# A change to a kernel

A Trainium2 kernel in raw Bass for eight cores. Each change is traced through the code before it is run; then its result is given, and at the end why.

## The inputs

From the reference program:

~~~python
kernel_name = 'mk_early_fusion_d1_tok_img1024_r4_94bd29'
~~~

The reference program's inputs, by name, type and shape, before any split over the cores:

~~~text
x: float32 [32, 3, 96, 96]
txt: float32 [32, 32, 256]
L0_tok_W: float32 [256, 768]
L0_tok_b: float32 [256]
L0_tok_pos_embd: float32 [1, 36, 256]
L0_attn_Wqkv: float32 [768, 256]
L0_attn_Wg: float32 [16, 256]
L0_attn_bg: float32 [16]
L0_attn_Wb: float32 [16, 256]
L0_attn_bb: float32 [16]
L0_attn_Wout: float32 [256, 256]
L0_ffn_router_w: float32 [256, 8]
L0_ffn_w1: float32 [8, 256, 256]
L0_ffn_w2: float32 [8, 256, 256]
L0_ffn_shared_gate_up: float32 [256, 512]
L0_ffn_shared_down: float32 [256, 256]
L0_ffn_shared_gate_w: float32 [256, 1]
~~~

## The kernel

This version passes the check below. Parts that the changes do not touch are left out, as marked.

~~~python
from contextlib import ExitStack
import concourse.bass as bass
from concourse import mybir
F32 = mybir.dt.float32
I32 = mybir.dt.int32
U32 = mybir.dt.uint32
ALU = mybir.AluOpType
ACT = mybir.ActivationFunctionType
AX = mybir.AxisListType
P = 128
CORES = 8
B_ALL = 32
B = B_ALL // CORES
D = 256
KD = D // P
H, DH = 16, 16
PATCHES, TXT = 36, 32
T = PATCHES + TXT
PD = 768
KP = PD // P
E = 8
F = 256
EPS_LN = 1e-5
EPS_N2 = 1e-24
STEPS = (PATCHES, TXT)
TILES = len(STEPS)
TOK = tuple(B * s for s in STEPS)
TOK_MAX = max(TOK)
PARTS = tuple(-(-t // P) for t in TOK)
DIMS = DH // KD
SUB = tuple(t // n for t, n in zip(TOK, PARTS))
C = 4
HALVES = 2
ROWS = DH // HALVES
LANES = B * H
assert HALVES * LANES == P
QUAD = H * HALVES
QUADS = P // QUAD
TURNS = ROWS // QUADS
CHUNKS = tuple(s // C for s in STEPS)
CHUNK0 = (0, CHUNKS[0])
KK = C * (C - 1) // 2
QK = C * (C + 1) // 2
MAGIC = 0x5F3759DF
NEWTON, ROOT_STEPS = 2 + 3 * 3, 1 + 3
KEYS_END, QUERIES_END = (NEWTON, NEWTON + ROOT_STEPS), (NEWTON + ROOT_STEPS,) * TILES
RSTD_BANK, GATE_BANK, PAIR_BANK, QK_BANK = (4, 6), (7, 7), (0, 0), (5, 7)
PAIRS_AT = (0, CHUNKS[0] * KK)
NORMS_AT = ((0, STEPS[0]), (2 * STEPS[0], 2 * STEPS[0] + STEPS[1]))
NORMS = 2 * sum(STEPS)
FIRST_NORMS = STEPS[0]
NORM_BANK = (6, 4)
LOGITS_BANK = (7, 0)
C_BIAS, C_POS = 0, KD
C_HEADS = C_POS + KD * PATCHES
C_IDENT = C_HEADS + QUAD
C_IOTA = C_IDENT + P
C_GATE = C_IOTA + E
CONSTS = C_GATE + 2
PIECES = 3
PIECE = KP // PIECES
UNITS = E + 2
UP_BANKS = 3
SUMS_AT = (9,)
FIRST_DOWN = (5, 0, 6, 1, 7, 2, 3, 4, E)
DOWN_BEFORE = 7
LATE_SUMS_BEHIND = 2
EARLY = (2, 4)
LAST_UP = (0, 1, 2, 3, 4, E, E + 1, 5, 6, 7)
# ... lines 70 to 75 stand in the diff
CELL_BANK = {(0, 0): 6, (0, 1): 1, (0, 2): 2, (1, 0): 5, (1, 1): 7}
CELL_GROUPS = tuple(CELL_BANK)
CELL_MOST = 512 // (2 * C * DH)
CELLS_AT = {(0, 2): (0, 1), (0, 5): (0, 2), (0, 8): (1, 0)}
LANE_DIMS = (((0, 6), (6, DIMS)), ((0, DIMS),))
LANES_DONE = tuple(sum(len(p) for p in LANE_DIMS[:i + 1]) for i in range(TILES))
KEY_BANK, QUERY_BANK, VALUE_BANK = ((1, 2), (3,)), ((1, 2), (1,)), 3
def group_no(i, grp):
    return sum(len(g) for g in GROUPS[:i]) + grp
def cell_end(i, grp):
    a, b = GROUPS[i][grp]
    return min(b, a + CELL_MOST)
def largest_group(solves):
    return max(GROUPS[i][grp][1] - GROUPS[i][grp][0] for i, grp in solves)
def group_of(i, c):
    return next(n for n, (a, b) in enumerate(GROUPS[i]) if a <= c < b)
SUMS = (((0, 4), (4, 7)), ((0, 3), (3, 6)))
HALVED = SUMS[1][-1][1]
SUM_END = tuple(g[-1][1] for g in SUMS)
SUM0 = (0, len(SUMS[0]))
READS = 2
OLAST0 = (0, CHUNKS[0] - SUM_END[0])
WARM_PIECE, WARM_MEAN = (9, 2, 3), 2
WARM_OUT, WARM_TURN, WARM_NORM = 10, 3, 5
POOL_AHEAD = 1
LANES_PLAN = (0, 3, 2, 0, 0, 0, 0, 0, 0)
PREPARE_PLAN = (1, 3, 3, 2, 2, 2, 1, 0, 3)
POOL_PLAN = (5, 1, 3, 1, 2, 2, 2, 0)
FILL_FROM = 3
POOL_CLEARED = 1 + 2 * TILES
POOL_WEIGHTS = 5
WEIGHTS_AT = ((4, 1), (5, 1), (6, 1))
OUTPUTS_AT = {}
def fused_block(nc, patches, txt, consts, w_patch, w_qkvg, w_out, w_router, w_up, w_down, w_shared_up,
                w_shared_down, outs):
    with ExitStack() as ctx:
        def sb(name, shape, dt=F32):
            return ctx.enter_context(nc.sbuf_tensor(name, shape, dt))
        def per_tile(name, shape_of, dt=F32):
            return [sb(f"{name}{i}", shape_of(i), dt) for i in range(TILES)]
        def sem(name):
            return ctx.enter_context(nc.semaphore(name))
        cst = sb("cst", [P, CONSTS])
        patch_room = sb("patch_room", [P, KP * (D + TOK[0])])
        wp = patch_room[:, 0:KP * D].rearrange("p (k d) -> p k d", k=KP)
        xin = patch_room[:, KP * D:].rearrange("p (k t) -> p k t", k=KP)
        wq_room = sb("wq_room", [P, KD * (3 * D + 2 * QUAD)])
        wq = wq_room[:].rearrange("p (k d) -> p k d", k=KD)
        wo = sb("wo", [P, TURNS, D])
        wo_mean = sb("wo_mean", [P, TURNS])
        wr = sb("wr", [P, KD, E + 1])
        wu = sb("wu", [P, E, KD, F])
        wd = sb("wd", [P, E, KD, D])
        wsu = sb("wsu", [P, KD, 2 * F])
        wsd = sb("wsd", [P, KD, D])
        mean_w = sb("mean_w", [P, P])
        half_gate = sb("half_gate", [P, 2])
        minus_half = sb("minus_half", [P, max(PARTS)])
        ident = cst[:, C_IDENT:C_IDENT + P]
        heads_of = cst[:, C_HEADS:C_IDENT]
        dims_of = sb("dims_of", [P, DIMS, QUAD])
        h = per_tile("h", lambda i: [P, KD, TOK[i]])
        h1 = per_tile("h1", lambda i: [P, KD, TOK[i]])
# ... lines 139 to 148 left out
        q_s, k_s, q_sq, k_sq = ([heads(n, i) for i in range(TILES)] for n in range(4))
        v_s = [heads(4, i, "p (k b t) -> p k b t") for i in range(TILES)]
# ... lines 151 to 159 left out
        key_norms = [inv[:, NORMS_AT[i][0]:NORMS_AT[i][0] + STEPS[i]] for i in range(TILES)]
        query_norms = [inv[:, NORMS_AT[i][1]:NORMS_AT[i][1] + STEPS[i]] for i in range(TILES)]
# ... lines 162 to 174 left out
        S = sb("S", [P, sum(CHUNKS), ROWS, DH])
# ... lines 176 to 201 left out
        comb = per_tile("comb", lambda i: [SUB[i], PARTS[i], E + 1])
        cb = wq_room[:, 0:(E + 1) * TOK[0]].rearrange("p (t e) -> p e t", e=E + 1)
        hs = [room[:, 0:(E + 1) * KD * TOK[i]].rearrange("p (e k t) -> p e k t", e=E + 1, k=KD)
              for i, room in enumerate((heads_room, patch_room))]
        hprod = per_tile("hprod", lambda i: [P, KD, TOK[i]])
        out_s = [sb("out_s0", [P, KD, TOK[0]]), sb("out_s1", [TOK[1], D])]
        comb_d = nc.dram_tensor("comb_d", [TOK[0], E + 1], F32).ap()
        bank = [ctx.enter_context(nc.psum_tensor(f"bank{n}", [P, 512], F32)) for n in range(8)]
# ... lines 210 to 242 left out
        out_stored = [sem(f"out_stored{i}") for i in range(TILES)]
        (pe_patch, pe_mean, pe_var, pe_rstd, pe_k, pe_q, pe_gate, pe_v, pe_klanes, pe_vlanes, pe_qlanes, pe_n2, pe_kk, pe_qk, pe_lane_rstd, pe_sums, pe_turned, pe_wout,
         pe_router, pe_up, pe_down, pe_last_down, pe_h1) = (
            sem(n) for n in ("pe_patch", "pe_mean", "pe_var", "pe_rstd", "pe_k", "pe_q", "pe_gate", "pe_v", "pe_klanes", "pe_vlanes",
                             "pe_qlanes", "pe_n2",
                             "pe_kk", "pe_qk", "pe_lane_rstd", "pe_sums", "pe_turned", "pe_wout", "pe_router", "pe_up", "pe_down",
                             "pe_last_down", "pe_h1"))
# ... lines 250 to 259 left out
        (dve_const, dve_h, dve_xc, dve_vare, dve_x2, dve_kkp, dve_n2, dve_z, dve_newton, dve_beta, dve_gi, dve_bgi,
         dve_first, dve_A, dve_xk, dve_solve, dve_X, dve_PQ, dve_prod, dve_w, dve_terms, dve_S, dve_o,
         dve_h1, dve_lg, dve_z9, dve_route, dve_comb, dve_hprod, dve_hw, dve_out, dve_scaled, dve_acc) = (
            sem(n) for n in ("dve_const", "dve_h", "dve_xc", "dve_vare", "dve_x2", "dve_kkp", "dve_n2", "dve_z",
                             "dve_newton", "dve_beta", "dve_gi", "dve_bgi", "dve_first", "dve_A", "dve_xk", "dve_solve",
                             "dve_X", "dve_PQ", "dve_prod", "dve_w", "dve_terms", "dve_S", "dve_o",
                             "dve_h1", "dve_lg", "dve_z9", "dve_route", "dve_comb", "dve_hprod", "dve_hw",
                             "dve_out", "dve_scaled", "dve_acc"))
        block = ctx.enter_context(nc.Block())
        def norm_no(phase, i):
            return phase * TILES + i
        def solves(eng, i, grp, at, counted, keys_done, product_done, done, room, pairs=None):
            a, b = GROUPS[i][grp]
            def keys():
                eng.wait_ge(k_in, LANES_DONE[i])
                eng.wait_ge(dve_first, i + 1)
                eng.tensor_tensor(X[i][:, a:b, :, ROWS:], kin[i].rearrange("p j (n c) -> p n c j", c=C)[:, a:b],
                                  first_k[i][:, a:b].unsqueeze(3).to_broadcast([P, b - a, C, DH]), ALU.mult)\
                   .then_inc(keys_done, 1)
            def product(s):
                left = C - 1 - s
                if s == 0:
                    eng.wait_ge(dve_A, (i + 1) * (C - 1))
                    eng.wait_ge(keys_done, at + 1)
                    eng.wait_ge(pool_xv, group_no(i, grp) + 1)
                    if pairs is not None:
                        eng.wait_ge(act_pairs, C - 1)
                if at or s:
                    eng.wait_ge(done, counted * (C - 1) + s)
                shape = [P, b - a, left, ROWS + DH]
                eng.tensor_tensor(room[:, 0:b - a, 0:left], X[i][:, a:b, s:s + 1].to_broadcast(shape),
                                  (A[i] if pairs is None else pairs)[:, a:b, s + 1:C, s].unsqueeze(3).to_broadcast(shape), ALU.mult)\
                   .then_inc(product_done, 1)
            def subtract(s):
                left = C - 1 - s
                eng.wait_ge(product_done, counted * (C - 1) + s + 1)
                eng.tensor_tensor(X[i][:, a:b, s + 1:C], X[i][:, a:b, s + 1:C], room[:, 0:b - a, 0:left],
                                  ALU.subtract).then_inc(done, 1)
            return [keys] + [part for s in range(C - 1) for part in (lambda s=s: product(s), lambda s=s: subtract(s))]
        def key_products(eng, i, done):
            eng.wait_ge(act_k, i + 1)
            k = k_s[i].rearrange("p b k (n c) -> p (b k) n c", c=C)
            out = kk_prod[i][:].rearrange("p b k n s -> p (b k) n s")
            for c in range(1, C):
                at = c * (c - 1) // 2
                eng.tensor_tensor(out[:, :, :, at:at + c],
                                  k[:, :, :, c:c + 1].to_broadcast([P, B * KD, CHUNKS[i], c]), k[:, :, :, 0:c],
                                  ALU.mult).then_inc(done, 1)
        @block.sync
        def _(sp):
            for n in range(PIECES):
                at = slice(n * PIECE, (n + 1) * PIECE)
                sp.dma_start(xin[:, at], patches[:, at]).then_inc(ld_patch[n], 16)
            sp.dma_start(wp[:, KP - 1:], w_patch[:, KP - 1:]).then_inc(ld_wpatch[PIECES - 1], 16)
            sp.dma_start(h[1][:], txt).then_inc(ld_txt, 16)
            sp.dma_start(wq[:, :, D:2 * D], w_qkvg[:, :, D:2 * D]).then_inc(ld_wk, 16)
            sp.wait_ge(pe_qk, TILES)
            sp.dma_start(wo[:], w_out).then_inc(ld_out, 16)
            sp.dma_start(wr[:], w_router).then_inc(ld_router, 16)
            sp.dma_start(wu[:], w_up).then_inc(ld_up, 16)
            sp.dma_start(wsu[:], w_shared_up).then_inc(ld_shared, 16)
            sp.dma_start(wsd[:], w_shared_down).then_inc(ld_shared, 16)
            sp.dma_start(wd[:], w_down).then_inc(ld_down, 16)
            sp.wait_ge(dve_comb, 1)
            sp.dma_start(comb_d.rearrange("(n s) e -> s n e", n=PARTS[0]), comb[0][:]).then_inc(comb_stored, 16)
            sp.wait_ge(pe_v, TILES)
# ... lines 326 to 339 stand in the diff
                for n, (l, r) in enumerate(pairs):
                    mm = pe.matmul(dst, l, r, start=(n == 0), stop=(n == len(pairs) - 1))
                if done is not None:
                    mm.then_inc(done, 1)
            def means(i):
                if i == 0:
                    pe.wait_ge(dve_h, 1)
                else:
                    pe.wait_ge(ld_txt, 16)
                matmuls(stats(0, i)[:, 0:TOK[i]], [(mean_w[:], h[i][:, d, :]) for d in range(KD)], pe_mean)
            def attended_means(i):
                matmuls(bank[4][:, 0:TOK[i]],
                        [(mean_w[:], h[i][:, d, :]) for d in range(KD)]
                        + [(wo_mean[:, n:n + 1].to_broadcast([P, P]), o_heads[i][:, n]) for n in range(TURNS)], pe_mean)
            def variances(phase, i):
                n, s = norm_no(phase, i), SUB[i]
                pe.wait_ge(act_sq, n + 1)
                for part in range(PARTS[i]):
                    matmuls(stats(phase, i)[0:s, VAR + part:VAR + part + 1],
                            [(sq[i][:, d, part * s:(part + 1) * s], mean_w[:, 0:1]) for d in range(KD)],
                            pe_var if part == PARTS[i] - 1 else None)
            def deviations(i):
                s = SUB[i]
                pe.wait_ge(pool_rstd, norm_no(1, i) + 1)
                for part in range(PARTS[i]):
                    matmuls(stats(1, i)[:, RSTD + part * s:RSTD + (part + 1) * s],
                            [(rstd[i][:, part:part + 1].to_broadcast([s, P]), ident[0:s, 0:s])],
                            pe_rstd if part == PARTS[i] - 1 else None)
            def by_lane(dst, pairs_of, done):
                for b in range(B):
                    matmuls(dst[b * QUAD:(b + 1) * QUAD], pairs_of(b), done if b == B - 1 else None)
            def lane_deviations(i):
                t, s = STEPS[i], SUB[i]
                def of(col):
                    def pairs(b):
                        part, first = divmod(b * t, s)
                        return [(col[:, part:part + 1].to_broadcast([s, QUAD]), ident[0:s, first:first + t])]
                    return pairs
                if i == 1:
                    pe.wait_ge(dve_n2, 1)
                pe.wait_ge(dve_vare, i + 1)
                by_lane(bank[RSTD_BANK[i]][:, t:2 * t], of(vare[i]), None)
                pe.wait_ge(pool_rstd, i + 1)
                by_lane(bank[RSTD_BANK[i]][:, 0:t], of(rstd[i]), pe_lane_rstd)
            def project(i, m, blk):
                t, first = TOK[i], m * D + blk * P
                if i == 0 and m == 0 and blk == 0:
                    pe.wait_ge(k_in, 1)
                if i >= 1 and blk == 0:
                    pe.wait_ge((act_qsq, act_ksq, v_in)[m], i)
                    if m == 1:
                        pe.wait_ge(k_in, LANES_DONE[0])
                if i == 0 and blk == 0:
                    pe.wait_ge((ld_wq, ld_wk, ld_wvg)[m], 16)
                matmuls(bank[1 + m][:, blk * t:(blk + 1) * t],
                        [(wq[:, d, first:first + P], xc[i][:, d, :]) for d in range(KD)],
                        (pe_q, pe_k, pe_v)[m] if blk == KD - 1 else None)
            def gates(i):
                t = STEPS[i]
                if i == 0:
                    pe.wait_ge(ld_wvg, 16)
                else:
                    pe.wait_ge(dve_z, 1)
                for m in range(2):
                    first = 3 * D + m * QUAD
# ... lines 405 to 409 left out
            def key_lanes(i, part):
# ... lines 411 to 415 left out
                else:
                    pe.wait_ge(act_k, TILES)
                    pe.wait_ge(v_in, TILES)
                dims_by_lane(i, part, KEY_BANK, k_s[i], pe_klanes)
            def query_lanes(i, part):
                if i == 0 and part == 0:
                    pe.wait_ge(act_qsq, TILES)
                elif i == 0:
                    pe.wait_ge(act_ksq, TILES)
                else:
                    pe.wait_ge(act_q, TILES)
# ... lines 427 to 458 left out
            def query_products(i):
                pe.wait_ge(pool_qkp, (i + 1) * C)
                if i == 0:
                    pe.wait_ge(dve_vare, TILES)
                else:
                    pe.wait_ge(dve_z, TILES)
# ... lines 465 to 509 left out
            def up(i, u, dst, x):
# ... lines 511 to 515 left out
                for f in range(KD):
                    cols = slice(f * P, (f + 1) * P)
                    shared = slice((u - E) * F + f * P, (u - E) * F + (f + 1) * P)
                    matmuls(dst[:, f * t:(f + 1) * t],
                            [(wu[:, u, d, cols] if u < E else wsu[:, d, shared], x[:, d, :]) for d in range(KD)],
                            pe_up if f == KD - 1 else None)
            def first_up(u):
                if u < UP_BANKS:
                    pe.wait_ge(dve_terms, CHUNKS[0])
                    pe.wait_ge((q_in, q_in, k_in)[u], LANES_DONE[1])
                else:
                    old = u - UP_BANKS
                    if old < EARLY[0]:
                        pe.wait_ge(dve_scaled, old + 1)
                    else:
                        pe.wait_ge(act_hs, old + 1)
                if u < EARLY[0]:
                    pe.wait_ge(dve_xc, norm_no(1, 0) + 1)
                else:
                    pe.wait_ge(dve_x2, 1)
                up(0, u, bank[1 + u % UP_BANKS], xc[0] if u < EARLY[0] else x2[0])
            def down(n):
                e, t = FIRST_DOWN[n], TOK[0]
                if n == 0:
                    pe.wait_ge(ld_down, 16)
                    pe.wait_ge(dve_PQ, TILES * C)
                    pe.wait_ge(dve_terms, CHUNKS[0] + cell_end(1, 0))
                if e < POOL_WEIGHTS:
                    pe.wait_ge(pool_hw, e + 1)
                else:
                    pe.wait_ge(dve_hw, e - POOL_WEIGHTS + 1)
                for blk in range(KD):
                    cols = slice(blk * P, (blk + 1) * P)
                    for f in range(KD):
                        mm = pe.matmul(bank[5 + blk][:, 0:t], wd[:, e, f, cols] if e < E else wsd[:, f, cols],
                                       hs[0][:, e, f, :], start=(n == 0 and f == 0), stop=(n == E and f == KD - 1))
                if n == E:
                    mm.then_inc(pe_down, 1)
            def last_up(n):
                u = LAST_UP[n]
                if n < len(LAST_BANKS):
                    if LAST_BANKS[n] == 4:
                        pe.wait_ge(dve_h1, TILES)
                    if n == 0:
                        pe.wait_ge(act_hs, E + 1)
                        pe.wait_ge(dve_hprod, 1)
                else:
                    old = LAST_UP[n - len(LAST_BANKS)]
                    if old < EARLY[1]:
                        pe.wait_ge(dve_scaled, EARLY[0] + old + 1)
                    elif old == E + 1:
                        pe.wait_ge(dve_hprod, TILES)
                    else:
                        pe.wait_ge(act_hs, E + 2 + LAST_HIDDEN.index(old))
                if u < EARLY[1]:
                    pe.wait_ge(dve_xc, norm_no(1, 1) + 1)
                else:
                    pe.wait_ge(dve_x2, TILES)
                up(1, u, bank[LAST_BANKS[n % len(LAST_BANKS)]], xc[1] if u < EARLY[1] else x2[1])
            def last_down(n):
                e = LAST_DOWN[n]
                if n < 2:
                    pe.wait_ge(dve_out, 1)
                else:
                    pe.wait_ge(dve_acc, n - 1)
                if e == E:
# ... lines 582 to 590 stand in the diff
                tr.then_inc(pe_h1, 1)
            def warm(n):
                for _ in range(n):
                    pe.matmul(bank[3][:, 0:P], mean_w[:], mean_w[:], start=True, stop=True)
            pe.wait_ge(dve_const, 1)
            for n in range(PIECES):
                warm(WARM_PIECE[n])
                pe.wait_ge(ld_patch[n], 16)
                pe.wait_ge(ld_wpatch[n], 32 if n == PIECES - 1 else 16)
                for blk in range(KD):
                    for k in range(n * PIECE, (n + 1) * PIECE):
                        mm = pe.matmul(bank[(7, 6)[blk]][:, 0:TOK[0]], wp[:, k, blk * P:(blk + 1) * P], xin[:, k, :],
                                       start=(k == 0), stop=(k == KP - 1))
                    if n == PIECES - 1:
                        mm.then_inc(pe_patch, 1)
            warm(WARM_MEAN)
            means(0)
            means(1)
            pe.wait_ge(dve_xc, 1)
            project(0, 1, 0)
            variances(0, 0)
            project(0, 1, 1)
            gates(0)
            lane_deviations(0)
            first_key_norms()
            variances(0, 1)
            key_lanes(0, 0)
            key_lanes(0, 1)
            for blk in range(KD):
                project(0, 2, blk)
            key_products(0)
            value_lanes(0)
            gates(1)
            lane_deviations(1)
            for blk in range(KD):
                project(0, 0, blk)
            for blk in range(KD):
                project(1, 1, blk)
            other_norms(0, 1)
            for blk in range(KD):
                project(1, 2, blk)
            for blk in range(KD):
                project(1, 0, blk)
            other_norms(1, 0)
            other_norms(1, 1, pe_n2)
            key_products(1)
            value_lanes(1)
            query_products(0)
            query_lanes(0, 0)
            query_lanes(0, 1)
            key_lanes(1, 0)
            query_products(1)
            query_lanes(1, 0)
            pe.wait_ge(dve_PQ, C)
            output_sums(0, 0)
            pe.wait_ge(k_in, LANES_DONE[1])
            output_sums(0, 1)
            warm(WARM_OUT)
            heads_turned(0)
            warm(WARM_TURN)
            attention_out(0)
            attended_means(0)
            warm(WARM_NORM)
            variances(1, 0)
# ... lines 655 to 690 left out
        def _(act):
            act.preload_act_table_set("silu_and_others")
            for n in range(PIECES):
                at = slice(n * PIECE, min((n + 1) * PIECE, KP - 1))
                act.dma_start(wp[:, at], w_patch[:, at]).then_inc(ld_wpatch[n], 16)
            act.dma_start(cst[:], consts).then_inc(ld_const, 16)
            act.dma_start(wq[:, :, 2 * D:], w_qkvg[:, :, 2 * D:]).then_inc(ld_wvg, 16)
            act.dma_start(wq[:, :, 0:D], w_qkvg[:, :, 0:D]).then_inc(ld_wq, 16)
# ... lines 699 to 730 left out
            def lanes(dst, i, part, banks, ready, done):
                act.wait_ge(ready, (i and LANES_DONE[i - 1]) + part + 1)
                by_dim = dst[i][:].rearrange("p (k j) t -> p k j t", k=KD)
                act.activation(by_dim[:, :, slice(*LANE_DIMS[i][part])], lane_block(banks[i][part], i, part), ACT.Copy)\
# ... lines 735 to 770 left out
            def cells(i, grp):
                a, b = GROUPS[i][grp][0], cell_end(i, grp)
                keys, ends = cell_operands(i, grp)
                if (i, grp) == (0, 0):
                    act.wait_ge(act_guard, TILES)
# ... lines 776 to 794 left out
            def pairs():
                act.wait_ge(dve_A, TILES * (C - 1))
                for s in range(C - 1):
                    act.activation(pairs_kept[:, :, s + 1:C, s], A[1][:, :, s + 1:C, s], ACT.Copy).then_inc(act_pairs, 1)
            def output_weight_means():
                act.wait_ge(ld_out, 16)
                for n in range(TURNS):
                    act.activation(sq[n][:].rearrange("p k t -> p (k t)")[:, 0:D], wo[:, n], ACT.Copy, scale=1.0 / D,
# ... lines 803 to 812 left out
            def hidden(e):
                if e < EARLY[0]:
                    act.wait_ge(dve_scaled, e + 1)
                    src = hs[0][:, e]
# ... lines 817 to 819 left out
                act.activation(hs[0][:, e], src, ACT.Silu).then_inc(act_hs, 1)
            def last_hidden(e):
                n = LAST_UP.index(e)
                if e < EARLY[1]:
                    act.wait_ge(dve_scaled, EARLY[0] + e + 1)
                    src = hs[1][:, e]
                else:
                    act.wait_ge(pe_up, UNITS + n + 1)
                    src = blocks(LAST_BANKS[n % len(LAST_BANKS)], 1)
                act.activation(hs[1][:, e], src, ACT.Silu).then_inc(act_hs, 1)
            def last_tokens_turned():
                act.wait_ge(pe_h1, 1)
                act.activation(out_s[1][:], bank[7][0:TOK[1], 0:D], ACT.Copy).then_inc(act_h1, 1)
# ... lines 833 to 899 left out
        def _(pool):
            pool.memset(minus_half[:], -0.5).then_inc(pool_const, 1)
            for i in range(TILES):
# ... lines 903 to 910 left out
            def query_products(i):
# ... lines 912 to 915 left out
                for c in range(C):
                    at = c * (c + 1) // 2
                    pool.tensor_tensor(out[:, :, :, at:at + c + 1],
                                       q[:, :, :, c:c + 1].to_broadcast([P, B * KD, CHUNKS[i], c + 1]),
                                       k[:, :, :, 0:c + 1], ALU.mult).then_inc(pool_qkp, 1)
# ... lines 921 to 928 left out
            def decays(i):
# ... lines 930 to 936 left out
                for c in range(1, C):
                    pool.wait_ge(pool_gam, i * C + c)
                    pool.tensor_tensor(gam[i][:, :, c, 0:c + 1], gam[i][:, :, c - 1, 0:c + 1],
                                       alpha[:, :, c:c + 1].to_broadcast([P, n, c + 1]), ALU.mult).then_inc(pool_gam, 1)
            def value_weights(i):
                pool.wait_ge(act_gate, i + 1)
                pool.tensor_tensor(beta_v[i][:], gate[i][:, 1], rstd_l[i][:], ALU.mult).then_inc(pool_beta, 1)
            def values(i, grp):
# ... lines 945 to 947 left out
                pool.tensor_tensor(X[i][:, a:b, :, 0:ROWS], vin[i][:].rearrange("p (n c) r -> p n c r", c=C)[:, a:b],
                                   wide(beta_v[i][:].rearrange("p (n c) -> p n c", c=C)[:, a:b], ROWS), ALU.mult)\
                    .then_inc(pool_xv, 1)
            def last_keys(i, grp):
# ... lines 952 to 954 left out
                pool.tensor_tensor(kend[i][:, a:b], by_dim(kin[i])[:, a:b], over_dims(gi[i][:, a:b, C - 1]), ALU.mult).then_inc(pool_kend, 1)
            def query_decays(i):
                inv_q = query_norms[i].rearrange("p (n c) -> p n c", c=C)
                pool.wait_ge(dve_newton, QUERIES_END[i])
                pool.tensor_tensor(first_q[i][:], gam[i][:, :, :, 0], inv_q, ALU.mult).then_inc(pool_gq, 1)
                pool.wait_ge(dve_gi, i + 1)
                pool.tensor_tensor(gq[i][:], gi[i][:], wide(inv_q, C), ALU.mult).then_inc(pool_gq, 1)
            def queries(i, grp):
# ... lines 963 to 965 left out
                pool.tensor_tensor(qdec[i][:, a:b], by_dim(qin[i])[:, a:b], over_dims(first_q[i][:, a:b]), ALU.mult).then_inc(pool_qdec, 1)
            def read_out(i, c):
                g = CHUNK0[i] + c
                grp = group_of(i, c)
                if i:
                    if c < SUM_END[0]:
                        pool.wait_ge(pe_sums, next(n + 1 for n, (a, b) in enumerate(SUMS[0]) if a <= c < b))
# ... lines 973 to 976 left out
                else:
# ... lines 978 to 981 left out
                    pool.tensor_tensor(read_slots(i, c)[:, 0:DH],
                                       S[:, g].rearrange("p r j -> p j r").unsqueeze(3).to_broadcast(shape),
                                       qdec[i][:, c].unsqueeze(2).to_broadcast(shape), ALU.mult).then_inc(pool_read, 1)
# ... lines 985 to 988 left out
                pool.tensor_tensor(read_slots(i, c)[:, DH:DH + C],
                                   W[i][:, c].rearrange("p r s -> p s r").unsqueeze(3).to_broadcast(shape),
                                   PQ[i][:, c].unsqueeze(2).to_broadcast(shape), ALU.mult).then_inc(pool_read, 1)
            def halved(c):
                half = (DH + C) // 2
                pool.wait_ge(pool_read, READS * (CHUNK0[1] + c + 1))
                pool.tensor_tensor(read[:, c, 0:half], read[:, c, 0:half], read[:, c, half:2 * half], ALU.add)\
                    .then_inc(pool_halved, 1)
            def weighted(e):
                pool.wait_ge(act_hs, e + 1)
                pool.wait_ge(comb_in, 16)
                pool.tensor_tensor(hs[0][:, e], hs[0][:, e], cb[:, e].unsqueeze(1).to_broadcast([P, KD, TOK[0]]),
                                   ALU.mult).then_inc(pool_hw, 1)
# ... lines 1002 to 1042 left out
        def _(dve):
            dve.memset(mean_w[:], 1.0 / D).then_inc(dve_const, 1)
            dve.memset(terms[:, :, :, C], 0.0).then_inc(dve_S, 1)
            dve.wait_ge(ld_const, 16)
            dve.tensor_scalar(half_gate[:], cst[:, C_GATE:C_GATE + 2], 0.5, None, ALU.mult)\
# ... lines 1048 to 1051 left out
            def patch_tokens():
                pos = cst[:, C_POS:C_HEADS].rearrange("p (k t) -> p k t", k=KD)
                for blk in range(KD):
                    dve.wait_ge(pe_patch, blk + 1)
                    ins = dve.scalar_tensor_tensor(
# ... lines 1057 to 1059 left out
                        pos[:, blk].unsqueeze(1).to_broadcast([P, B, PATCHES]), ALU.add, ALU.add)
# ... lines 1061 to 1067 left out
            def variance(phase, i):
                dve.wait_ge(pe_var, norm_no(phase, i) + 1)
                dve.tensor_scalar(vare[i][:], stats(phase, i)[0:SUB[i], VAR:VAR + PARTS[i]], EPS_LN, None, ALU.add)\
                   .then_inc(dve_vare, 1)
            def normalised(i):
                t = TOK[i]
                dve.wait_ge(pe_rstd, i + 1)
                dve.tensor_tensor(x2[i][:], xc[i][:],
                                  stats(1, i)[:, RSTD:RSTD + t].unsqueeze(1).to_broadcast([P, KD, t]), ALU.mult)\
                   .then_inc(dve_x2, 1)
            def gate_logits(i):
# ... lines 1079 to 1081 left out
                dve.tensor_tensor(gate_z[i][:], bank[GATE_BANK[i]][:, 0:2 * t].rearrange("p (m t) -> p m t", m=2),
                                  rstd_l[i][:].unsqueeze(1).to_broadcast([P, 2, t]), ALU.mult).then_inc(dve_z, 1)
# ... lines 1084 to 1090 left out
            def newton(squares, guess, half_step):
                return [lambda: dve.tensor_tensor(half_step, guess, guess, ALU.mult),
                        lambda: dve.scalar_tensor_tensor(half_step, half_step, -0.5, squares, ALU.mult, ALU.mult),
                        lambda: dve.scalar_tensor_tensor(guess, half_step, 1.5, guess, ALU.add, ALU.mult)]
            def first_inverse_norms():
# ... lines 1096 to 1104 left out
                runs = [lambda: dve.tensor_scalar(bits[:], squares.bitcast(I32), 1, None, ALU.logical_shift_right),
                        lambda: dve.tensor_scalar(guess.bitcast(I32), bits[:], -1, MAGIC, ALU.mult, ALU.add),
                        *newton(squares, guess, half_step) * 3]
                return [step(k, run) for k, run in enumerate(runs)]
            def other_inverse_norms():
# ... lines 1110 to 1121 left out
                return [step(k, run) for k, run in enumerate(runs)]
            def by_chunk(ap):
                return ap.rearrange("p j (n c) -> p n c j", c=C)
            def couplings(i):
# ... lines 1126 to 1128 left out
                def betas():
                    dve.wait_ge(dve_newton, KEYS_END[i])
                    dve.wait_ge(act_gate, i + 1)
                    dve.tensor_tensor(beta_i[i][:], gate[i][:, 1].rearrange("p (n c) -> p n c", c=C), inv_k,
                                      ALU.mult).then_inc(dve_beta, 1)
                def decays():
                    dve.wait_ge(pool_gam, (i + 1) * C)
                    dve.tensor_tensor(gi[i][:], gam[i][:, :, :, 1:C + 1],
                                      inv_k.unsqueeze(2).to_broadcast([P, n, C, C]), ALU.mult).then_inc(dve_gi, 1)
                def first():
                    dve.wait_ge(dve_beta, i + 1)
                    dve.tensor_tensor(first_k[i][:], gam[i][:, :, :, 0], beta_i[i][:], ALU.mult).then_inc(dve_first, 1)
                def weighted_decays():
                    dve.wait_ge(dve_gi, i + 1)
                    dve.tensor_tensor(bgi[i][:], gi[i][:], beta_i[i][:].unsqueeze(3).to_broadcast([P, n, C, C]),
                                      ALU.mult).then_inc(dve_bgi, 1)
                def with_products():
                    dve.wait_ge(dve_bgi, i + 1)
                    dve.wait_ge(pe_kk, i + 1)
                    for c in range(1, C):
                        at = c * (c - 1) // 2
                        dve.tensor_tensor(A[i][:, :, c, 0:c], kk[:, :, at:at + c], bgi[i][:, :, c, 0:c], ALU.mult)\
                           .then_inc(dve_A, 1)
                return [betas, decays, first, weighted_decays, with_products]
            def query_couplings(i):
                qk = qk_sums(i).rearrange("p (n s) -> p n s", s=QK)
                def couple(c):
# ... lines 1156 to 1160 left out
                    dve.tensor_tensor(PQ[i][:, :, 0:c + 1, c], qk[:, :, at:at + c + 1], gq[i][:, :, c, 0:c + 1],
                                      ALU.mult).then_inc(dve_PQ, 1)
                return [lambda c=c: couple(c) for c in range(C)]
            def outputs(i, c):
                dve.wait_ge(pool_read, READS * (CHUNK0[i] + c + 1))
                dve.tensor_reduce(o_lane[i][:, :, c * C:(c + 1) * C], read_slots(i, c).rearrange("p x r k -> p r k x"), AX.X,
                                  ALU.add).then_inc(dve_o, 1)
            def chunk(i, c, fill):
# ... lines 1169 to 1190 left out
                else:
                    dve.tensor_tensor(prod[:, :, :, 0:DH], S[:, g].unsqueeze(2).to_broadcast(shape),
                                      keys.unsqueeze(1).to_broadcast(shape), ALU.mult)\
# ... lines 1194 to 1197 left out
                    dve.tensor_reduce(W[i][:, c], prod[:], AX.X, ALU.add, negate=True).then_inc(dve_w, 1)
# ... lines 1199 to 1209 left out
                dve.tensor_tensor(terms[:, :, :, 0:C], W[i][:, c].unsqueeze(2).to_broadcast(shape),
                                  ends.unsqueeze(1).to_broadcast(shape), ALU.mult)\
# ... lines 1212 to 1216 left out
                dve.tensor_reduce(S[:, g + 1], terms[:], AX.X, ALU.add).then_inc(dve_S, 1)
# ... lines 1218 to 1221 left out
            def residual(i):
# ... lines 1223 to 1225 left out
                dve.tensor_tensor(h1[i][:], xc[i][:], bank[4][:, 0:t].unsqueeze(1).to_broadcast([P, KD, t]), ALU.add)\
                   .then_inc(dve_h1, 1)
            ROUTE = [11 + 2 * n for n in PARTS]
            def routing(i):
# ... lines 1230 to 1253 left out
                    dve.max_index(topi[i][:, part], top8[i][:, part], lg[i][:, part, 0:E]).then_inc(dve_route, 1)
                def denominators():
                    dve.wait_ge(act_t9, i + 1)
                    dve.tensor_scalar(den[i][:], t, -1.0, 1.0, ALU.mult, ALU.add).then_inc(dve_route, 1)
                def weights():
                    dve.wait_ge(dve_route, r + ROUTE[i])
                    dve.tensor_tensor(comb[i][:, :, 0:E], chosen[i][:], rsum[i][:].unsqueeze(2).to_broadcast(shape),
                                      ALU.mult).then_inc(dve_comb, 1)
                return [
                    logits, *(lambda part=part: largest(part) for part in range(n)), gate, less_largest,
                    *(lambda part=part: place(part) for part in range(n)),
                    step(0, lambda: dve.tensor_copy(topf[i][:], topi[i][:])),
                    denominators,
                    step(1, lambda: dve.tensor_tensor(mask1[i][:], iota, topf[i][:, :, 0:1].to_broadcast(shape),
                                                      ALU.is_equal)),
                    step(2, lambda: dve.reciprocal(rden[i][:], den[i][:])),
                    step(1, lambda: dve.tensor_tensor(mask2[i][:], iota, topf[i][:, :, 1:2].to_broadcast(shape),
                                                      ALU.is_equal)),
                    step(4, lambda: dve.scalar_tensor_tensor(ex[i][:], t, 1.0, rden[i][:], ALU.add, ALU.mult)),
                    step(5, lambda: dve.tensor_tensor(mask[i][:], mask1[i][:], mask2[i][:], ALU.add)),
                    step(6, lambda: dve.tensor_reduce(esum[i][:], ex[i][:], AX.X, ALU.add)),
                    step(0, lambda: dve.tensor_scalar(comb[i][:, :, E:E + 1], t9[i][:, :, E:E + 1], 0.5, 0.5, ALU.mult,
                                                      ALU.add)),
                    step(7, lambda: dve.tensor_tensor(chosen[i][:], ex[i][:], mask[i][:], ALU.mult)),
                    step(8, lambda: dve.reciprocal(rsum[i][:], esum[i][:])),
                    weights,
                ]
            def shared_product(i):
                if i == 0:
                    count, src = UNITS, bank[1 + (E + 1) % UP_BANKS]
                    dve.wait_ge(act_hs, E + 1)
                else:
                    n = LAST_UP.index(E + 1)
                    count, src = UNITS + n + 1, bank[LAST_BANKS[n % len(LAST_BANKS)]]
                    dve.wait_ge(act_hs, E + 2 + LAST_HIDDEN.index(E))
                dve.wait_ge(pe_up, count)
                dve.tensor_tensor(hprod[i][:], src[:, 0:KD * TOK[i]].rearrange("p (k t) -> p k t", k=KD), hs[i][:, E],
                                  ALU.mult).then_inc(dve_hprod, 1)
            def weighted(e):
                if e == E:
                    dve.wait_ge(dve_hprod, 1)
                else:
                    dve.wait_ge(act_hs, e + 1)
                dve.wait_ge(comb_in, 16)
                dve.tensor_tensor(hs[0][:, e], hprod[0][:] if e == E else hs[0][:, e],
                                  cb[:, e].unsqueeze(1).to_broadcast([P, KD, TOK[0]]), ALU.mult).then_inc(dve_hw, 1)
            def final():
                t = TOK[0]
                dve.wait_ge(pe_down, 1)
                for blk in range(KD):
                    ins = dve.tensor_tensor(out_s[0][:, blk], bank[5 + blk][:, 0:t], h1[0][:, blk], ALU.add)
                ins.then_inc(dve_out, 1)
            def scaled(i, e):
                if i == 0:
                    count, at = e + 1, 1 + e % UP_BANKS
                    if e == 0:
                        dve.wait_ge(pe_qlanes, LANES_DONE[1])
                else:
                    n = LAST_UP.index(e)
                    count, at = UNITS + n + 1, LAST_BANKS[n % len(LAST_BANKS)]
                dve.wait_ge(pe_up, count)
                dve.wait_ge(act_rstd, i + 1)
                dve.tensor_tensor(hs[i][:, e], blocks(at, i),
                                  rstd_all[i][:].unsqueeze(1).to_broadcast([P, KD, TOK[i]]), ALU.mult)\
# ... lines 1318 to 1331 stand in the diff
            variance(0, 0)
            key_products(dve, 0, dve_kkp)
            def solving(i, grp):
                at = DVE_SOLVES.index((i, grp))
                return solves(dve, i, grp, at, at + 1, dve_xk, dve_solve, dve_X, solve_room[at], pairs_kept if i else None)
            guarded(0)
            keys_norms, other_norms = first_inverse_norms(), other_inverse_norms()
            gate_logits(0)
            for part in keys_norms[:2] + [lambda: variance(0, 1)] + keys_norms[2:] + couplings(0):
                part()
            def first_solve(cols, ready, count):
                a, b = GROUPS[0][0]
                ready()
                for s in range(C - 1):
                    left = C - 1 - s
                    shape = [P, b - a, left, cols.stop - cols.start]
                    product = dve_room[:, 0:b - a, 0:left, cols]
                    if count + s:
                        dve.wait_ge(dve_X, count + s)
                    dve.tensor_tensor(product, X[0][:, a:b, s:s + 1, cols].to_broadcast(shape),
                                      A[0][:, a:b, s + 1:C, s].unsqueeze(3).to_broadcast(shape), ALU.mult)\
                       .then_inc(dve_solve, 1)
                    dve.wait_ge(dve_solve, count + s + 1)
                    dve.tensor_tensor(X[0][:, a:b, s + 1:C, cols], X[0][:, a:b, s + 1:C, cols], product,
                                      ALU.subtract).then_inc(dve_X, 1)
            def keys_ready():
                solving(0, 0)[0]()
                dve.wait_ge(dve_A, C - 1)
                dve.wait_ge(dve_xk, 1)
            def values_ready():
                dve.wait_ge(pool_xv, 1)
            first_solve(slice(ROWS, ROWS + DH), keys_ready, 0)
            first_solve(slice(0, ROWS), values_ready, C - 1)
            gate_logits(1)
            gaps = [[[[] for _ in range(5)] for _ in range(CHUNKS[i])] for i in range(TILES)]
            def spread(parts, places):
                for part, (i, c, gap) in zip(parts, places, strict=True):
                    gaps[i][c][gap].append(part)
            def free(i, first, gaps_of=range(5)):
                return [(i, c, gap) for c in range(first, CHUNKS[i]) for gap in gaps_of]
            gaps[0][1][2].append(lambda: guarded(1))
            spread(other_norms, [(0, 1, 2)] + [(0, 2, 0)] * 3)
            spread(solving(0, 1), [(0, 1, 1), (0, 1, 3), (0, 1, 3), (0, 1, 4), (0, 1, 4), (0, 2, 1), (0, 2, 1)])
            spread(query_couplings(0), [(0, 2, 3)] * C)
            parts = couplings(1) + solving(1, 0)
            spread(parts, free(0, FILL_FROM)[:len(parts)])
            spread(query_couplings(1), [(0, 7, 1), (0, 7, 2), (0, 7, 3), (0, 7, 4)])
            spread([lambda: outputs(0, 7), lambda: outputs(0, 8)], [(0, 8, 1), (0, 8, 2)])
            parts = ([lambda: attended(0), lambda: residual(0), lambda: variance(1, 0), lambda: normalised(0),
                      *(lambda e=e: scaled(0, e) for e in range(EARLY[0]))] + routing(0))
            spread(parts, [(1, 0, 1), (1, 0, 3), (1, 0, 4), (1, 1, 1), (1, 1, 3)] + [(1, 1, 4)] * 9 + [(1, 2, 0)] * (len(parts) - 14))
            spread([lambda e=e: weighted(e) for e in range(POOL_WEIGHTS, POOL_WEIGHTS + len(WEIGHTS_AT))],
                   [(1, *at) for at in WEIGHTS_AT])
            for c, (at, gap) in OUTPUTS_AT.items():
                gaps[1][at][gap].append(lambda c=c: outputs(1, c))
            for i in range(TILES):
                for c in range(CHUNKS[i]):
                    turn = iter(gaps[i][c])
                    def fill():
                        for part in next(turn):
                            part()
                    chunk(i, c, fill)
            for c in range(SUM_END[1] + len(OUTPUTS_AT), CHUNKS[1]):
                outputs(1, c)
# ... lines 1396 to 1411 left out
def kernel(x, txt, L0_tok_W, L0_tok_b, L0_tok_pos_embd, L0_attn_Wqkv, L0_attn_Wg, L0_attn_bg, L0_attn_Wb, L0_attn_bb,
# ... lines 1413 to 1430 left out
    w_turned = a(L0_attn_Wout).T.reshape(H, HALVES, TURNS, QUADS, D).transpose(3, 0, 1, 2, 4).reshape(P, TURNS, D)
    w_q, w_k, w_v = a(L0_attn_Wqkv).reshape(3, D, D)
    by_dim = [w.reshape(H, KD, DIMS, D).transpose(1, 0, 2, 3).reshape(D, D) for w in (w_q, w_k)]
    by_row = w_v.reshape(H, HALVES, ROWS, D).transpose(2, 0, 1, 3).reshape(D, D)
    gates = [a(w)[lane_head[0:QUAD]] for w in (L0_attn_Wg, L0_attn_Wb)]
    shared = {
# ... lines 1437 to 1442 left out
        "w_down": a(L0_ffn_w2).reshape(E, KD, P, D).transpose(2, 0, 1, 3),
# ... lines 1444 to 1455 left out
    outs = [nc.dram_tensor(f"out{i}", shape, F32, kind="ExternalOutput").ap()
            for i, shape in enumerate(((P, KD, TOK[0]), (TOK[1], D)))]
    fused_block(nc, outs=outs, **aps)
    results = run_bass_kernel_spmd(nc, ins, core_ids=list(range(CORES))).results
    image, text = (np.stack([results[c][f"out{i}"] for c in range(CORES)]) for i in range(TILES))
    image = image.reshape(CORES, P, KD, B, PATCHES).transpose(0, 3, 4, 2, 1).reshape(B_ALL, PATCHES, D)
    return np.concatenate([image, text.reshape(B_ALL, TXT, D)], axis=1)
~~~

## The check

Each version is built for the chip and then run in the instruction-level simulator with its race detector on. The run must end, and the outputs must be finite and agree with the reference within bounds. A version can fail by a data race, a semaphore race, a deadlock, NaN or inf, wrong values, a read of memory that it has not written, or a refusal by the build. The simulator fills memory that was never written with NaN and refuses most reads of bytes that still belong to an earlier tile. The race detector takes semaphore waits and drains, with what follows from them, as order. Queue order serves between TensorE's matmuls and transposes, except in the row-tile case below; on another engine it does not order a compute instruction's write after an earlier compute instruction's read, whatever the distance. It also counts as data races, when nothing orders them, two engines on one PSUM bank and 32-partition quadrant, reads included; two matmuls from different row tiles of one tiling mode into one bank and quadrant; and two Pool instructions in which different Q7 cores both read or both write the same 16 partitions, the cores being counted from each operand's start partition. A wait on an engine's compute instruction covers its earlier compute instructions. Most reads of SBUF or PSUM bytes last written under another tensor's name are refused, padding included.

## Change 1, to the kernel above

~~~diff
--- before.py
+++ after.py
@@ -70,6 +70,7 @@
 LAST_HIDDEN = tuple(u for u in LAST_UP if u <= E)
 LAST_DOWN = (0, 1, 2, 3, 4, E, 5, 6, 7)
 LAST_BANKS = (1, 2, 3, 4)
+LAST_HALVES = (slice(0, P), slice(P, D))
 GROUPS = (((0, 3), (3, 6), (6, 9)), ((0, 3), (3, 8)))
 DVE_SOLVES = ((0, 0), (0, 1), (1, 0))
 POOL_SOLVES = ((0, 2), (1, 1))
@@ -326,14 +327,13 @@
             sp.wait_ge(comb_stored, 16)
             sp.dma_start(wq_room[:, 0:(E + 1) * TOK[0]], comb_d.rearrange("t e -> (t e)").unsqueeze(0)
                          .to_broadcast([P, (E + 1) * TOK[0]])).then_inc(comb_in, 16)
-            for i in range(TILES):
-                if i == 0:
-                    sp.wait_ge(dve_out, 1)
-                else:
-                    sp.wait_ge(dve_acc, E + 1)
-                sp.dma_start(outs[i], out_s[i][:]).then_inc(out_stored[i], 16)
-            for i in range(TILES):
-                sp.wait_ge(out_stored[i], 16)
+            sp.wait_ge(dve_out, 1)
+            sp.dma_start(outs[0], out_s[0][:]).then_inc(out_stored[0], 16)
+            for half, cols in enumerate(LAST_HALVES):
+                sp.wait_ge(dve_acc, E + 1 + half)
+                sp.dma_start(outs[1][:, cols], out_s[1][:, cols]).then_inc(out_stored[1], 16)
+            sp.wait_ge(out_stored[0], 16)
+            sp.wait_ge(out_stored[1], 32)
         @block.tensor
         def _(pe):
             def matmuls(dst, pairs, done=None):
@@ -582,9 +582,11 @@
                     pe.wait_ge(dve_hprod, TILES)
                 else:
                     pe.wait_ge(act_hs, E + 2 + LAST_HIDDEN.index(e))
-                matmuls(bank[5 + n % 2][0:TOK[1], 0:D],
-                        [(hprod[1][:, f, :] if e == E else hs[1][:, e, f, :],
-                          wd[:, e, f, :] if e < E else wsd[:, f, :]) for f in range(KD)], pe_last_down)
+                parts = (slice(0, D),) if n < E else LAST_HALVES
+                for cols in parts:
+                    matmuls(bank[5 + n % 2][0:TOK[1], cols],
+                            [(hprod[1][:, f, :] if e == E else hs[1][:, e, f, :],
+                              wd[:, e, f, cols] if e < E else wsd[:, f, cols]) for f in range(KD)], pe_last_down)
             def last_tokens_turned():
                 for blk in range(KD):
                     tr = pe.transpose(bank[7][0:TOK[1], blk * P:(blk + 1) * P], h1[1][:, blk, :], ident)
@@ -1318,14 +1320,15 @@
                    .then_inc(dve_scaled, 1)
             def added(n):
                 e = LAST_DOWN[n]
-                dve.wait_ge(pe_last_down, n + 1)
                 if n == 0:
                     dve.wait_ge(act_h1, 1)
                     dve.wait_ge(dve_comb, TILES)
                 else:
                     dve.wait_ge(dve_acc, n)
-                dve.scalar_tensor_tensor(out_s[1][:], bank[5 + n % 2][0:TOK[1], 0:D], comb[1][:, 0, e:e + 1],
-                                         out_s[1][:], ALU.mult, ALU.add).then_inc(dve_acc, 1)
+                for half, cols in enumerate((slice(0, D),) if n < E else LAST_HALVES):
+                    dve.wait_ge(pe_last_down, n + 1 + half)
+                    dve.scalar_tensor_tensor(out_s[1][:, cols], bank[5 + n % 2][0:TOK[1], cols], comb[1][:, 0, e:e + 1],
+                                             out_s[1][:, cols], ALU.mult, ALU.add).then_inc(dve_acc, 1)
             patch_tokens()
             centred(0)
             centred(1)
~~~

### Trace

1. Hunks in order.
   - Constants: `LAST_HALVES = (slice(0, P), slice(P, D))` is new, giving columns 0:128 and 128:256.
   - Sync engine: the loop over `outs` is unrolled. `outs[1]` is now stored in two column halves, with waits on `dve_acc` at `E + 1 + half` and a final wait of 32 on `out_stored[1]`.
   - Tensor engine, `last_down`: for the last n the single matmul group into `bank[5 + n % 2]` becomes two groups by columns, each incrementing `pe_last_down`.
   - Vector engine, `added`: for the last n there are two `scalar_tensor_tensor` instructions, each behind its own `pe_last_down` wait and each incrementing `dve_acc`. The wait on `pe_last_down` moves behind the others.

2. Names and shapes. P = 128 and D = 256 are defined above `LAST_HALVES`, so the slices are real. B = 4, STEPS[1] = 32, TOK[1] = 128. `out_s[1]` is [128, 256] fp32 and `outs[1]` is (TOK[1], D) = [128, 256]. Each half is [128, 128] on both sides of the DMA, 512 contiguous bytes per partition. Both slices lie inside their tensors.

3. Semaphore counts for `pe_last_down`. `LAST_DOWN` has nine entries, n = 0..8, and E = 8. For n = 0..7, `parts` holds one slice, so each trip adds 1: value n + 1, reaching 8 after n = 7. For n = 8 the two groups bring it to 9 and then 10. `added(n)` for n = 0..7 has half = 0 and waits for n + 1, that is 1..8. `added(8)` waits for 9 and then 10. The counts match, and each value is reached by a distinct matmul.

4. Semaphore counts for `dve_acc`. n = 0..7 adds up to 8, and n = 8 takes it to 9 and 10. The sync engine waits for `E + 1 + half`, which is 9 and then 10. `last_down(n)` waits for `n - 1`, at most 7 at n = 8. Could this deadlock? `last_down(8)` needs `added(6)` done, which needs `last_down(6)` and `added(5)`, so the chain runs forward and no cycle appears.

5. Two stores share `out_stored[1]`. The Trainium skill's DMA page warns that with two DMAs in flight on one semaphore, an intermediate value does not say which has landed. Here the only wait printed is for the total, 32, which both must complete to reach. That closes the concern for the final wait.

6. `out_s[1]` accesses at the end. Half 0 of `added(8)` reads and writes columns 0:128 after `dve.wait_ge(dve_acc, n)`, that is 8, so the full-width write of n = 7 has finished. Half 1 touches columns 128:256 under the same wait already passed. The first store reads columns 0:128 after `dve_acc` 9, while half 1 may still write columns 128:256. Those bytes are disjoint, and the second store follows value 10. No SBUF conflict arises.

7. Operands of the split matmul. The stationary side is `hs[1][:, 7, f, :]` (e = LAST_DOWN[8] = 7), and the moving side is `wd[:, 7, f, cols]`, 128 columns. The output is `bank[5][0:128, cols]`, since 5 + 8 % 2 = 5. All are legal. For `start`, `matmuls` sets it at n == 0 of each group, so the second group's start clears the written bits of the whole of bank 5 over the quadrants it writes. Does that damage the first group? The first group has issued its last matmul before the second begins, and clearing bits leaves data intact. Values in columns 0:128 stand.

8. Reuse of bank 5 by n = 8. The earlier user of bank 5 in this sequence is n = 6. `last_down(8)` waits for `dve_acc` 7, which `added(6)` sets after its read. So the first group's write is ordered behind that read. The waits stand before the loop over `parts`, so both groups are behind it.

9. Now the vector read against the second group. The tensor queue for n = 8 runs:
   - group 0: two matmuls into bank 5, columns 0:128, partitions 0:128, `pe_last_down` becomes 9;
   - group 1: two matmuls into bank 5, columns 128:256, partitions 0:128, `pe_last_down` becomes 10.

   The vector queue for n = 8 runs:
   - wait for `pe_last_down` 9, then `scalar_tensor_tensor` reading `bank[5 + n % 2][0:TOK[1], cols]` with columns 0:128;
   - wait for 10, then the read of columns 128:256.

   Question: is anything ordering group 1's writes against the first vector read? The vector engine proceeds at value 9, which only covers group 0. Between the two trips of `for cols in parts:` the tensor engine has no wait at all, so group 1 goes ahead as soon as group 0 issues. In the other direction, group 1 does not wait for `dve_acc` 9. Neither order is imposed.

10. Do the disjoint columns help? Columns 0:128 and 128:256 of fp32 are bytes 0 to 511 and 512 to 1023 of one 2 KiB bank. Both accesses cover partitions 0:128, all four quadrants. The Trainium skill's PSUM page states that two engines on the same bank and quadrant collide even at disjoint columns, with a tensor write against a vector read among the measured pairs, and that PSUM must be guarded by bank and quadrant rather than by address. The check counts the same as a data race. The earlier code had one group and one wait for it, so the full tensor work on bank 5 preceded the read; the split removes that property for the last trip only.

11. Other trips. For n = 0..7 there is one group per bank, and banks 5 and 6 alternate. `added(7)` reads bank 6 while n = 8 writes bank 5: different banks. `last_tokens_turned` uses bank 7 and is untouched. The moved `pe_last_down` wait still stands directly before each read, so the new order of waits leaves nothing unguarded.

12. Weighing. Counts, shapes, stores and values close. The remaining fault is the unordered pair in bank 5: group 1's matmuls against the vector read of half 0 at n = 8. No printed wait orders them on any schedule, so a detector working from semaphore order should report it. The forecast is a data race by PSUM bank conflict, met at the last down-projection.

Verdict before the run: it fails with a data race (chance of passing: 4 in 100).

### Result

The version failed with a data race.

~~~text
PsumBankConflict: PSUM bank conflict (core 0): DVE READ(bank5) and the earlier PE WRITE(bank5) both use PSUM bank 5, partitions 0-31, and nothing orders them: the earlier instruction is PE instruction #613 and engine DVE is only synchronized with PE instructions through #611.
Prior Instruction I-841 :  PE Matmult out=[dt.float32@bank5_set+128:[[512, 128], [1, 128]]] in=[dt.float32@wd_set+3968:[[4096, 128], [1, 128]], dt.float32@patch_room_set+1920:[[2400, 128], [1, 128]]] start_tensor_calc=False stop_tensor_calc=True tile_size=(128, 128) tile_position=(0, 0)  update:S[pe_last_down]++1
Current Instruction I-1863 : DVE TensorScalarPtr wait:S[pe_last_down]>=9 out=[dt.float32@out_s1_set:[[256, 128], [1, 128]]] in=[dt.float32@bank5_set:[[512, 128], [1, 128]], dt.float32@comb1_set+7:[[9, 128], [1, 1]], dt.float32@out_s1_set:[[256, 128], [1, 128]]] op0=AluOpType.mult reverse0=False op1=AluOpType.add reverse1=False apply_transpose=False is_tensor_scalar_addr=False is_scalar_tensor_tensor=True is_tensor_tensor_scan=False negate_second_output=False  update:S[dve_acc]++1
~~~

## Trying a fix

Steps 9, 10 and 12 found this. PE #613 is group 1's final matmul (`bank5_set+128`), `pe_last_down` 10; I-1863 waits for 9, reaching #611. Group 1 moves to bank 6, behind `dve_acc` 8, since `added(7)` reads that bank; `added(8)` follows it.

~~~diff
--- before.py
+++ after.py
@@ -584,6 +584,8 @@
                     pe.wait_ge(act_hs, E + 2 + LAST_HIDDEN.index(e))
                 parts = (slice(0, D),) if n < E else LAST_HALVES
-                for cols in parts:
-                    matmuls(bank[5 + n % 2][0:TOK[1], cols],
+                for half, cols in enumerate(parts):
+                    if half:
+                        pe.wait_ge(dve_acc, n)
+                    matmuls(bank[5 + (n + half) % 2][0:TOK[1], cols],
                             [(hprod[1][:, f, :] if e == E else hs[1][:, e, f, :],
                               wd[:, e, f, cols] if e < E else wsd[:, f, cols]) for f in range(KD)], pe_last_down)
@@ -1328,5 +1330,5 @@
                 for half, cols in enumerate((slice(0, D),) if n < E else LAST_HALVES):
                     dve.wait_ge(pe_last_down, n + 1 + half)
-                    dve.scalar_tensor_tensor(out_s[1][:, cols], bank[5 + n % 2][0:TOK[1], cols], comb[1][:, 0, e:e + 1],
+                    dve.scalar_tensor_tensor(out_s[1][:, cols], bank[5 + (n + half) % 2][0:TOK[1], cols], comb[1][:, 0, e:e + 1],
                                              out_s[1][:, cols], ALU.mult, ALU.add).then_inc(dve_acc, 1)
             patch_tokens()
~~~

Group 0 stays in bank 5 and group 1 writes bank 6, so the first vector read shares no bank with later PE work. The new wait needs only `added(7)`, which depends on `pe_last_down` 8, already issued, so no cycle forms. Counts stay 9 and 10, and both sides choose the same bank and columns. The remaining risk is a second fault in the split stores or in left-out lines; it looks small. Chance of passing: 94 in 100.

The patched version passed the check.

The run confirms that the half-0 read is free of the conflict and that no second fault shows; the patched version was not run on a chip. The patch cures the fault and keeps both column halves. It gives up one overlap: group 1 can no longer start before `added(7)` has finished. Bank 7 would be another place, free once `act_h1` is reached, which `added(0)` waits for; that was not tested.

## Why change 1 failed

The rule that decides the case is on the Trainium skill's PSUM page and in the check: two engines on one bank and 32-partition quadrant conflict even at disjoint columns. The kernel before the change had one group and one wait for n = 8, so both matmuls of that trip preceded its read, and no later matmul followed in that bank without a wait.

A chip is exposed too: the page measures this pairing raising `PSUM_COLLISION`, with colliding reads returning wrong data. Whether the two overlap in a given execution was not tested.

The trace in hindsight. The forecast was right. Steps 9 and 10 decided it, and both hold. The message confirms the bank and the wait value, and names partitions 0-31, the first of the four quadrants.

Recounted on the failing version: `pe_last_down` 8, 9, 10; `dve_acc` 8, 9, 10; `out_stored[1]` 32; bank 5 for n = 8 and bank 6 for n = 7. The patched version leaves these counts as they are and moves the second half of n = 8 to bank 6.

The failing run does not test steps 5 and 6 on the stores; the patched version keeps those lines and passes.

To carry over. When a matmul into one PSUM bank is split so that another engine can start on the first part, check that the later part goes to another bank or quadrant, or is ordered against that read; disjoint columns do not separate them.
